# A change to a kernel

A Trainium2 kernel in raw Bass. Each change is traced through the code before it is run; then its result is given, and at the end why.

## The inputs

From the reference program:

~~~python
kernel_name = 'mk_cond_resid_d4_seqx_r8_c07b4d'
~~~

The reference program's inputs, by name, type and shape:

~~~text
x: float32 [32, 32, 256]
itok_B_1_198: int32 [32]
itok_B_0_6: int32 [32]
itok_Bx257_0_4111: int32 [32, 257]
itok_B_37_3939: int32 [32]
itok_B_0_15: int32 [32]
L0_cond_weights: float32 [200, 32, 32]
L1_cond_W: float32 [256, 256]
L1_cond_A: float32 [8, 16, 256]
L1_cond_Bm: float32 [8, 256, 16]
L1_cond_scalings: float32 [8]
L2_cond_Wq: float32 [256, 256]
L2_cond_Wk: float32 [128, 256]
L2_cond_Wv: float32 [128, 256]
L2_cond_Wo: float32 [256, 256]
L2_cond_q_norm_scale: float32 [32]
L2_cond_k_norm_scale: float32 [32]
L2_cond_k_blocks: float32 [4112, 4, 16, 32]
L2_cond_v_blocks: float32 [4112, 4, 16, 32]
L3_cond_W: float32 [16, 256, 256]
L3_cond_b: float32 [16, 256]
~~~

## The kernel

This version passes the check below. Parts that the changes do not touch are left out, as marked.

~~~python
from contextlib import ExitStack
import numpy as np
import concourse.bass as bass
from concourse import mybir
from concourse.alu_op_type import AluOpType as ALU
ACT = mybir.ActivationFunctionType
AX = mybir.AxisListType
F32 = mybir.dt.float32
BF16 = mybir.dt.bfloat16
I32 = mybir.dt.int32
P = 128
B, T, D = 32, 32, 256
KC = D // P
B4 = P // T
NT = B // B4
H, G, HD = 8, 4, 32
GS = H // G
KV = G * HD
BLOCK, WINDOW, NBLK = 16, 128, 257
# ... lines 20 to 24 left out
ADAPTERS, RANK = 8, 16
EXPERTS = 16
NCOND = 200
KEYS = 160
KB = KEYS - P
WB = 11
WROWS = WB * BLOCK
NU = 3
FLAT = B * WB
NW = 3
NWI = B * NW
NEW0 = 0
WIN0 = NEW0 + B * T
NROWS = WIN0 + NU * P * BLOCK
BIG = 1e30
TURN, PV = 6, 7
KEEP_O, PROJECT, KEEP_X3, LAYER3, RESULT = (PV + i for i in (1, 1, 2, 2, 3))
TAIL = RESULT + 1
# ... lines 43 to 49 stand in the diff
ROUND = 12582912.0
PI_SAFE = 3.1415925
EARLY = ("unit_seq", "unit_blk", "unit_row", "wr_seq", "wr_blk", "wr_row", "in_tile", "quad", "inv")
LATE = ("ident",)
# ... lines 54 to 89 left out
def program(nc, x, cond, adapter_idx, table, kv_lens, expert_ids, W0, W1, A1, B1, s1, Wq, Wk, Wv, Wo, q_norm, k_norm,
# ... lines 91 to 95 left out
    def sem(name):
        return ctx.enter_context(nc.semaphore(name))
    with ctx:
        kv_rows = nc.dram_tensor("kv_rows", [NROWS, 2 * KV], F32).ap()
        cst = sb("cst", [P, cols.width])
        def C(name, parts=P, a=0, b=None):
            lo, hi = cols.at[name]
            return cst[0:parts, lo + a:(hi if b is None else lo + b)]
        ident = C("ident")
        ones = sb("ones", [P, P])
        nat = sb("nat", [P, 2, 4, D])
# ... lines 107 to 109 left out
        WkvT = sb("WkvT", [P, KC, 2 * KV])
        WqT = sb("WqT", [P, KC, GS, KV])
        WoT = sb("WoT", [P, GS, D])
        BKV, BQ = natA, sb("BQ", [P, D])
        AT = sb("AT", [P, KC, P])
        BT = sb("BT", [P, D])
        xin = sb("xin", [P, NT, D])
        kvn = sb("kvn", [P, NT, 2 * KV])
        mixg = kvn[0:B, 0:4, :].rearrange("p n c -> p (n c)")
        mix = sb("mix", [P, NT, P])
        x1T = sb("x1T", [P, KC, B * T])
        x2T = sb("x2T", [P, KC, B * T])
        xaT = sb("xaT", [P, B * T])
        ksq = sb("ksq", [P, NT, KV])
# ... lines 124 to 148 left out
        tab_i = sb("tab_i", [P, 4], I32)
        tab = sb("tab", [P, 4])
        diag = sb("diag", [P, 4, P])
        hit = sb("hit", [P, B * WB])
        later = sb("later", [P, NWI])
        wr = sb("wr", [P, 4, BLOCK])
        bits_i = sb("bits_i", [P, 4], I32)
        bits = sb("bits", [P, 4])
        rows = sb("rows", [B, 3, WROWS])
        rowA = sb("rowA", [P, B], I32)
        rowB = sb("rowB", [P, NT], I32)
        scal = sb("scal", [P, 1])
# ... lines 161 to 174 left out
        VBD = xin[:, 0:4, :].rearrange("p n c -> p (n c)").rearrange("p (g b c) -> p g b c", g=2, b=B4)
        kvB = lambda g, c: kvB_own[:, g, c] if g < NT // 2 else xin[:, g, c]
        KT = sb("KT", [P, 2, B4, KEYS])
        QT = sb("QT", [P, NT, B4, GS * T])
# ... lines 179 to 186 left out
        PTB = sb("PTB", [P, 2, 2, P])
        oT = sb("oT", [P, 2, B4, GS, T])
        x3T = sb("x3T", [P, 2, KC, P])
        NE = 8
        We_own = sb("We", [P, NE // 2, KC, D])
        over_kvn = kvn[:, :, :].rearrange("p n c -> p (n c)").rearrange("p (e c o) -> p e c o", e=NE // 2, c=KC)
        We = lambda b: (We_own if b % NE < NE // 2 else over_kvn)[:, b % (NE // 2), :, :]
        be = sb("be", [P, 2, D])
        res = nat[:, :, 0, :]
# ... lines 196 to 211 stand in the diff
        s_bl = [sem(f"blocks_loaded{i}") for i in range(6)]
        s_perm = [sem(f"blocks_permuted{i}") for i in range(6)]
        s_winw = [sem(f"window_written{u}") for u in range(3)]
        s_neww = sem("new_rows_written")
        s_diag, s_brd, s_inr, s_cnt, s_val, s_nrow, s_rowf, s_rowT, s_rowi = (
            sem(n) for n in ("diagonals_ready", "blocks_broadcast", "writers_ready", "overwrites_counted", "valid_ready",
                             "new_row_found", "key_rows_ready", "key_rows_turned", "key_rows_int"))
        s_wt, s_wtA = sem("weights_turned_or_composed"), sem("weights_kept_act")
        s_w1i = sem("identity_added")
        s_mix, s_mixA = sem("mix_ready"), sem("mix_ready_act")
# ... lines 222 to 228 stand in the diff
        s_hi, s_dist, s_mask = sem("middles_ready"), sem("distances_ready"), sem("masks_ready")
        dist = lambda g: pr[:, g, 0, :, :] if g < 2 else \
            nat[:, g % 2, 1:4, :].rearrange("p m d -> p (m d)")[:, 0:B4 * KEYS].rearrange("p (b r) -> p b r", r=KEYS)
        s_kvA = [sem(f"kvA_loaded{i}") for i in range(B)]
        s_kvB = [sem(f"kvB_loaded{i}") for i in range(NT)]
        s_kt, s_kta, s_ktb = sem("k_turned"), sem("kA_kept"), sem("kB_kept")
        s_qtr, s_qt = sem("q_turned"), sem("qT_kept")
        s_vbd = sem("v_diagonal_ready")
        s_sc, s_mx, s_exp, s_ri, s_pn = (sem(n) for n in (
            "scores_ready", "max_ready", "exp_ready", "inverse_ready", "probs_ready"))
        s_pt, s_pts, s_pv, s_ot = sem("probs_turned"), sem("probs_kept"), sem("pv_done"), sem("o_kept")
        s_wo, s_x3, s_l3, s_res = sem("wo_done"), sem("x3_kept"), sem("layer3_done"), sem("result_ready")
        s_we = [sem(f"expert_loaded{i}") for i in range(NE)]
        s_be = [sem(f"expert_bias_loaded{i}") for i in range(2)]
        s_out = [sem(f"output_written{i}") for i in range(2)]
# ... lines 244 to 257 left out
        Q_BANK, Q_STEP = (5, 6, 1, 1), (4, 10, 14)
        def permutation(i):
            u, kv = LOADS[i]
            src = blk_src[i].rearrange("p (g o d) -> p g o d", g=G, o=BLOCK)
            return src, window[u].rearrange("p (o k g d) -> p k g o d", o=BLOCK, k=2, g=G)[:, kv, :, :, :]
        out_rows = out.rearrange("b t d -> (b t) d").rearrange("(n p) d -> n p d", p=P)
        @block.sync
        def _(sp):
# ... lines 266 to 278 stand in the diff
                    sp.wait_ge(s_perm[2 * u + kv], 1)
                r0 = WIN0 + u * P * BLOCK
                dst = kv_rows[r0:r0 + P * BLOCK, :].rearrange("(p o) c -> p (o c)", o=BLOCK)
                w = BLOCK * 2 * KV // parts
# ... lines 283 to 294 stand in the diff
            sp.wait_ge(s_ids, 16)
            def expert(b):
                g = b // B4
                if b >= NE:
                    sp.wait_ge(s_l3, (b - NE) // B4 + 1)
                if g >= 2 and b % B4 == 0:
                    sp.wait_ge(s_res, g - 1)
                if b == NE // 2:
                    sp.wait_ge(s_neww, 32)
# ... lines 304 to 311 left out
            for g in range(NT):
# ... lines 313 to 315 left out
                sp.wait_ge(s_res, g + 1)
                sp.dma_start(out_rows[g], res[:, g % 2, :]).then_inc(s_out[g % 2], 16)
# ... lines 318 to 321 left out
        def _(pool):
# ... lines 323 to 330 left out
            def link(ins):
                steps[0] += 1
                ins.then_inc(s_astep, 1)
                pool.wait_ge(s_astep, steps[0])
            ptt = pool.tensor_tensor
# ... lines 336 to 343 left out
            ptt(ang[:, :, 0, :], pos[:, :].unsqueeze(2).broadcast_to([P, NT, HD // 2]),
                C("inv").unsqueeze(1).broadcast_to([P, NT, HD // 2]), ALU.mult).then_inc(s_an, 1)
            pool.wait_ge(s_tidx, 1)
            table_1 = table.rearrange("b s -> (b s)").unsqueeze(1)
            for u in range(4):
                n = P if u < NU else NWI
                pool.indirect_dma_start(out=tab_i[0:n, u:u + 1], out_offset=None, in_=table_1,
                                        in_offset=bass.IndirectOffsetOnAxis(ap=tidx_i[0:n, u:u + 1], axis=0)).then_inc(s_tab[u], 16)
            def load_blocks(i):
                u, kv = LOADS[i]
# ... lines 354 to 360 stand in the diff
            link(ptt(hi[:, :], lens[:, 0:B], first[:, 0:B], ALU.subtract))
            link(pool.tensor_scalar(hi[:, :], hi[:, :], -1.0, (WINDOW - 1) / 2, ALU.mult, ALU.add))
            pool.tensor_scalar(hi[:, :], hi[:, :], C("in_tile"), None, ALU.subtract).then_inc(s_hi, 1)
            pool.wait_ge(s_wo_l, 16)
# ... lines 365 to 370 stand in the diff
                while landed[0] <= UNIT_OF[b]:
                    pool.wait_ge(s_winw[landed[0]], (16, 16, 64)[landed[0]])
                    landed[0] += 1
            def gather_b(g):
                if g == NT // 2:
                    pool.wait_ge(s_ss, 6)
                windows(B4 * g + B4 - 1)
                pool.indirect_dma_start(out=kvB(g, slice(0, 2 * KV)), out_offset=None, in_=written(B4 * g + B4 - 1),
# ... lines 379 to 386 stand in the diff
                    pool.wait_ge(s_winw[2], 64)
# ... lines 388 to 398 stand in the diff
                    g = n // B4
                    pool.wait_ge(s_kvB[g], 16)
                    if g == 0:
# ... lines 402 to 404 left out
                    pool.tensor_tensor(VBD[:, g % 2, :, :],
                                       kvB(g, slice(KV, 2 * KV)).unsqueeze(1).broadcast_to([P, B4, KV]),
                                       C("quad").unsqueeze(2).broadcast_to([P, B4, KV]), ALU.mult).then_inc(s_vbd, 1)
                if n >= 2:
                    k = n - 2
                    pool.wait_ge(s_ri, k + 1)
                    pool.tensor_tensor(prB[:, k // B4 % 2, :, k % B4, :], pr[:, k // B4 % 2, :, k % B4, P:KEYS],
                                       ri[:, k % 8, :].unsqueeze(2).broadcast_to([P, 2, KB]), ALU.mult).then_inc(s_pb, 1)
                while nxt < min(B, n + AHEAD):
                    gather_a(nxt)
                    nxt += 1
# ... lines 416 to 427 stand in the diff
            act.dma_start(nat[:, :, 3, :], Wo.rearrange("(c p) d -> p c d", p=P)).then_inc(s_wo_l, 16)
            act.wait_ge(s_set, 3)
            act.activation(warm[:, 0:1], eps[:, 0:1], ACT.Sin)
            def keep(nth, dst, src):
                act.wait_ge(s_wt, nth)
                act.copy(dst, src).then_inc(s_wtA, 1)
            square = lambda j: bank[j][:, :].rearrange("p (c o) -> p c o", c=2)
            def distance(g, j):
# ... lines 436 to 442 stand in the diff
                for c in range(KC):
                    act.wait_ge(s_l0, 2 * h + c + 1)
                    act.copy(x1T[:, c, 512 * h:512 * h + 512], bank[((5, 6), (4, 0))[h][c]][:, :]).then_inc(s_x1A, 1)
            act.wait_ge(s_mixz, 1)
            act.wait_ge(s_mixt, 1)
            for h in range(2):
# ... lines 449 to 470 stand in the diff
                src, dst = permutation(i)
                act.wait_ge(s_bl[i], 16)
                if i == 2:
                    for j in range(2):
                        act.wait_ge(s_perm[j], 1)
                if i == 4:
                    act.wait_ge(s_winw[0], 16)
                act.copy(dst, src).then_inc(s_perm[i], 1)
            permute(0)
            permute(1)
# ... lines 481 to 491 stand in the diff
                               bias=eps[:, 0:1], scale=1.0 / HD).then_inc(s_rt2, 1)
            def keep_qn(t):
                act.wait_ge(s_qp, t + 1)
                if t == 0:
                    act.wait_ge(s_perm[2], 1)
                b_ = bank[(5, 6, 0, 7)[t]][:, :].rearrange("p (j c) -> p j c", j=2)
                act.copy(qn[:, 2 * t:2 * t + 2, :], b_).then_inc(s_qk, 1)
                act.activation(xin[:, 2 * t:2 * t + 2, :], b_, ACT.Square).then_inc(s_qk, 1)
            def root_q(h):
                act.wait_ge(s_ss, h + 3)
                act.activation(rstd[:, 2 * h:2 * h + 2, :], ssq[:, 2 * h:2 * h + 2, :], ACT.Sqrt,
# ... lines 503 to 530 stand in the diff
            keep(6, W1T[:, :, :], square(1))
            keep(7, BT[:, :], bank[2][:, 0:D])
            root_q(1)
            keep_qn(2)
            keep(8, WoT[:, :, :], bank[3][:, :].rearrange("p (c o) -> p c o", c=2))
# ... lines 536 to 540 left out
            def keep_ka(g):
# ... lines 542 to 544 left out
                act.copy(KT[:, g % 2, :, 0:P], bank[1][:, :].rearrange("p (b r) -> p b r", b=B4)).then_inc(s_kta, 1)
            def keep_kb(g):
# ... lines 547 to 549 left out
                act.copy(KT[:, g % 2, :, P:KEYS], bank[1][:, 0:P].rearrange("p (b r) -> p b r", b=B4)).then_inc(s_ktb, 1)
            def keep_probs(seq):
# ... lines 552 to 562 left out
                act.copy(dst, bank[5 + seq % 2][:, 0:2 * P].rearrange("p (u r) -> p u r", u=2)).then_inc(s_pts, 1)
            keep_ka(0)
            keep_kb(0)
            for n in range(B + TURN):
# ... lines 567 to 575 left out
                                       accum_out=rs[:, n % 8, u:u + 1]).then_inc(s_exp, 1)
                if n == 0:
# ... lines 578 to 585 stand in the diff
                    keep_kb(n // B4 + 1)
                if n in Q_STEP:
                    keep_q(1 + Q_STEP.index(n))
                g = n // B4 + 2
                if g < NT:
# ... lines 591 to 599 left out
        def _(dve):
            ix = [0]
            def step(ins):
                ix[0] += 1
                ins.then_inc(s_ix, 1)
                dve.wait_ge(s_ix, ix[0])
            tt, ts, stt, cp = dve.tensor_tensor, dve.tensor_scalar, dve.scalar_tensor_tensor, dve.tensor_copy
# ... lines 607 to 621 left out
            step(dve.tensor_reduce(pick[:, 3:4], sel[:, 3, 0:B], AX.X, ALU.add))
            tt(tidx[:, 0:3], pick[:, 0:3], C("unit_blk"), ALU.add)
            step(ts(tidx[:, 3:4], pick[:, 3:4], C("wr_blk"), float(SLOTS - 1), ALU.add, ALU.min))
            step(ts(tidx[:, 0:3], tidx[:, 0:3], float(SLOTS - 1), None, ALU.min))
            tt(tidx_i[:, 0:3], tidx[:, 0:3], C("unit_row"), ALU.add).then_inc(s_ix, 1)
            tt(tidx_i[:, 3:4], tidx[:, 3:4], C("wr_row"), ALU.add).then_inc(s_ix, 1)
# ... lines 628 to 638 stand in the diff
            nstep = [0]
            def nlink(ins):
# ... lines 641 to 643 left out
            def norm_rotate(j, i, n0, nt, nh, heads, sq, cosp, sinp, ss, rr, scaled, sin_done, done):
                tiles = slice(n0, n0 + nt)
# ... lines 646 to 652 stand in the diff
                    nlink(dve.reciprocal(rr[:, tiles, :], rr[:, tiles, :]))
                    tt(heads, heads, rr[:, tiles, :].unsqueeze(3).broadcast_to(whole), ALU.mult).then_inc(scaled, 1)
                def cosines():
                    dve.wait_ge(scaled, i + 1)
                    nlink(tt(cosp, heads, table_of(0), ALU.mult))
                def sines():
                    tt(sinp, heads, table_of(1), ALU.mult).then_inc(sin_done, 1)
                def add_halves():
                    e0, e1 = slice(0, HD // 2), slice(HD // 2, HD)
                    dve.wait_ge(sin_done, i + 1)
                    tt(heads[:, :, :, e0], cosp[:, :, :, e0], sinp[:, :, :, e1], ALU.add).then_inc(s_nstep, 1)
                    tt(heads[:, :, :, e1], cosp[:, :, :, e1], sinp[:, :, :, e0], ALU.add).then_inc(s_nstep, 1)
                    nstep[0] += 2
                    dve.wait_ge(s_nstep, nstep[0])
                    dve.sem_inc(done, 1)
                return sums, scale, cosines, sines, add_halves
            k_part = [norm_rotate(1, h, 4 * h, 4, G, k_heads(h), k_sq(h), k_sq(h), k_sin(h), ssk, rstdk, s_kn, s_ksin, s_kready)
# ... lines 670 to 672 left out
            SUMS, BY_ROOT, COS, SIN, ADD = range(5)
            Q_PARTS = {1: (6, 7), 2: (8, 9), **{3 + k: (10 + k,) for k in range(1, 5)}, **{7 + k: (15 + k,) for k in range(1, 5)}}
            dve.wait_ge(s_mixg, 16)
            step(ts(mixg[:, 0:T * T:T + 1], mixg[:, 0:T * T:T + 1], 1.0, None, ALU.add))
            dve.transpose(xaT[0:T, :], mixg.rearrange("b (c d) -> b d c", c=T)).then_inc(s_mixt, 1)
            dve.wait_ge(s_mixt, 1)
            dve.wait_ge(s_cst, 16)
            dve.wait_ge(s_mixz, 1)
# ... lines 681 to 688 stand in the diff
            step(ts(turns[:, :, 0, :], ang[:, :, 0, :], float(1 / (2 * np.pi)), ROUND, ALU.mult, ALU.add))
            cp(ang[:, :, 1, :], ang[:, :, 0, :]).then_inc(s_ix, 1)
            ix[0] += 1
            step(ts(turns[:, :, 1, :], ang[:, :, 0, :], float(1 / (2 * np.pi)), 0.25, ALU.mult, ALU.add))
            step(ts(turns[:, :, 1, :], turns[:, :, 1, :], ROUND, None, ALU.add))
            step(ts(turns[:, :, :, :], turns[:, :, :, :], ROUND, None, ALU.subtract))
# ... lines 695 to 698 left out
            ts(ang[:, :, :, :], ang[:, :, :, :], PI_SAFE, -PI_SAFE, ALU.min, ALU.max).then_inc(s_an, 1)
# ... lines 700 to 702 left out
            step(ts(wr[0:NWI, 1, :], wr[0:NWI, 0, :], 0.0, None, ALU.is_ge))
            def scale_down(h):
                dve.wait_ge(s_xa, h + 1)
                tt(xaT[:, 512 * h:512 * h + 512].rearrange("p (b t) -> p b t", t=T),
                   bank[5 + h][:, :].rearrange("p (b t) -> p b t", t=T),
                   amask[:, 16 * h:16 * h + 16].unsqueeze(2).broadcast_to([P, 16, T]), ALU.mult).then_inc(s_xas, 1)
# ... lines 709 to 723 stand in the diff
            for k in (1, 2, 3):
                ts(bits_i[0:B, k:k + 1], bits_i[0:B, 0:1], 1 << k, None, ALU.bitwise_and).then_inc(s_ix, 1)
            ix[0] += 3
            dve.wait_ge(s_ix, ix[0])
            step(ts(bits_i[0:B, 0:1], bits_i[0:B, 0:1], 1, None, ALU.bitwise_and))
            step(cp(bits[0:B, :], bits_i[0:B, :]))
            for k in (1, 2, 3):
                ts(bits[0:B, k:k + 1], bits[0:B, k:k + 1], 1.0 / (1 << k), None, ALU.mult).then_inc(s_ix, 1)
            ix[0] += 3
            dve.wait_ge(s_ix, ix[0])
            dve.wait_ge(s_norms, 32)
            step(ts(ns[:, :, 0, :], ns[:, :, 0, :], 1.0, None, ALU.add))
            step(cp(ns[:, :, 1, :], ns[:, :, 0, :]))
            step(ts(ns[:, :, 1, HD // 2:HD], ns[:, :, 1, HD // 2:HD], -1.0, None, ALU.mult))
            def rotations(j):
                for k in range(2):
                    for hf in range(2):
# ... lines 741 to 777 stand in the diff
                dve.wait_ge(s_exp, 2 * n + 2)
                dve.reciprocal(ri[:, n % 8, :], rs[:, n % 8, :]).then_inc(s_ri, 1)
                dve.wait_ge(s_ri, n + 1)
                for u in range(2):
                    e_ = pr[:, n // B4 % 2, u, n % B4, 0:P]
                    ts(e_, e_, ri[:, n % 8, u:u + 1], None, ALU.mult).then_inc(s_pn, 1)
            for n in range(B + TAIL):
                if n < B:
# ... lines 786 to 789 left out
                    for u in range(2):
                        dve.wait_ge(s_sc, 2 * n + u + 1)
                        dve.tensor_tensor_reduce(S[:, n % 2, u, :], bank[2 + (2 * n + u) % 3][:, 0:KEYS], mask[:, n, :],
                                                 -SCALE, 3e38, ALU.add, ALU.min, nb[:, n % 4, u:u + 1]).then_inc(s_mx, 1)
                k = n - KEEP_X3
                if 0 <= k < B and k % B4 == B4 - 1:
# ... lines 796 to 801 left out
                    tt(x3T[:, g % 2, :, :], bank[7][:, 0:D].rearrange("p (c r) -> p c r", c=KC),
                       x2T[:, :, g * P:(g + 1) * P], ALU.add).then_inc(s_x3, 1)
                k = n - KEEP_O
                if 0 <= k < B and k % B4 == B4 - 1:
# ... lines 806 to 808 left out
                        dve.wait_ge(s_wo, g - 1)
                    cp(oT[:, g % 2, :, :, :].rearrange("p b s t -> p b (s t)"),
# ... lines 811 to 816 stand in the diff
                    masks(n // B4 + 1)
                k = n - RESULT
                if 0 <= k < B and k % B4 == B4 - 1:
# ... lines 820 to 824 left out
                    tt(res[:, g % 2, :], bank[7][:, D:2 * D], be[:, g % 2, :], ALU.add).then_inc(s_res, 1)
        @block.tensor
        def _(pe):
            mm, tr = pe.matmul, pe.transpose
            pe.wait_ge(s_cst, 16)
            def turn_square(j, src, m, waits):
                for s, v in waits:
                    pe.wait_ge(s, v)
                for kc in range(KC):
                    for oc in range(KC):
                        c0 = kc * D + oc * P
                        i_ = tr(bank[j][:, c0:c0 + P], src[:, oc, m, kc * P:(kc + 1) * P], ident)
                i_.then_inc(s_wt, 1)
            def mix_down(h):
                pe.wait_ge(s_mix, 2 * h + 2)
                pe.wait_ge(s_mixA, 2 * h + 2)
# ... lines 841 to 847 stand in the diff
                                mix[:, 4 * h + t, :], start=True, stop=True)
# ... lines 849 to 860 stand in the diff
                    c0 = u * P if u < NU else FLAT
                    i_ = mm(bank[7][0:NWI, c0:c0 + n], ones[0:n, 0:NWI], diag[0:n, u, 0:n], start=True, stop=True)
                i_.then_inc(s_brd, 1)
            def count_overwrites():
                pe.wait_ge(s_inr, 2)
                mm(bank[7][0:NWI, 448:448 + BLOCK], later[0:NWI, :], wr[0:NWI, 2, :], start=True, stop=True).then_inc(s_cnt, 1)
            def find_new_rows():
                pe.wait_ge(s_val, 1)
                hits = hit[0:NWI, :].rearrange("p (b j) -> p b j", j=WB)
                for j in range(WB):
                    i_ = mm(bank[7][0:B, j * BLOCK:(j + 1) * BLOCK], hits[:, :, j], wr[0:NWI, 3, :], start=True, stop=True)
                i_.then_inc(s_nrow, 1)
            def compose(j, at, src):
                for dc in range(KC):
                    for oc in range(KC):
                        mm(bank[j][:, dc * D:(dc + 1) * D], nat[:, oc, 0, dc * P:(dc + 1) * P], src(oc),
                           start=(oc == 0), stop=(oc == KC - 1))
                for oc in range(KC):
                    i_ = mm(bank[at][:, 0:D], natB[:, oc, :], src(oc), start=(oc == 0), stop=(oc == KC - 1))
                i_.then_inc(s_wt, 1)
            def layer1(k):
                oc, h = k % 2, k // 2
                if k == 0:
                    pe.wait_ge(s_wtA, 10)
                if k < 2:
                    pe.wait_ge(s_qk, NT)
                else:
                    pe.wait_ge(s_x2, k - 1)
                o = bank[(0, 7)[k % 2]]
# ... lines 890 to 903 stand in the diff
                    pe.wait_ge(s_wtA, 8)
                if i == 3:
                    pe.wait_ge(s_rowi, 5)
                for t in (2 * i, 2 * i + 1):
                    o = bank[(5, 6, 0, 7)[i]][:, (t % 2) * D:(t % 2) * D + D]
                    for kc in range(KC):
                        mm(o, x1T[:, kc, t * P:(t + 1) * P], WqT[:, kc, :, :].rearrange("p s c -> p (s c)"), start=(kc == 0), stop=False)
# ... lines 911 to 947 stand in the diff
            i_.then_inc(s_wt, 1)
            pe.wait_ge(s_wop, KC)
            for s in range(GS):
                for oc in range(KC):
                    c0 = s * D + oc * P
                    i_ = tr(bank[3][:, c0:c0 + P],
                            wo_s[:, oc, s * KV:(s + 1) * KV], ident)
            i_.then_inc(s_wt, 1)
            def turn_ka(g):
                if g >= 1:
                    pe.wait_ge(s_ktb, g)
                else:
                    pe.wait_ge(s_wtA, 11)
# ... lines 961 to 963 left out
                for j in range(B4):
                    b = B4 * g + j
                    pe.wait_ge(s_kvA[b], 16)
                    i_ = tr(bank[1][:, j * P:(j + 1) * P], kvA(b, slice(0, KV)), ident)
                i_.then_inc(s_kt, 1)
# ... lines 969 to 972 left out
            def scores(n):
# ... lines 974 to 978 left out
                for u in range(2):
# ... lines 980 to 982 left out
                    for k in range(2):
                        h = slice(HD * (2 * u + k), HD * (2 * u + k) + HD)
                        i_ = mm(bank[2 + i % 3][GS * T * k:GS * T * k + GS * T, 0:KEYS], QT[h, g, j, :], KT[h, g % 2, j, :],
                                start=True, stop=True)
                    i_.then_inc(s_sc, 1)
            def turn_probs(seq):
# ... lines 989 to 997 left out
                for u in range(2):
                    src = prB[:, g % 2, u, :, :].rearrange("p b r -> p (b r)") if j == 0 else pr[:, g % 2, u, j - 1, 0:P]
                    i_ = tr(bank[5 + seq % 2][:, u * P:(u + 1) * P], src, ident)
                i_.then_inc(s_pt, 1)
            def pv(n):
# ... lines 1003 to 1010 left out
                for k in range(G):
# ... lines 1012 to 1015 left out
                    i_ = mm(o, VBD[:, g % 2, j, HD * k:HD * k + HD], PTB[:, g % 2, k // 2, c], start=False, stop=True)
                i_.then_inc(s_pv, 1)
            def project(g):
# ... lines 1019 to 1023 left out
                for oc in range(KC):
                    for s in range(GS):
                        i_ = mm(bank[7][:, oc * P:(oc + 1) * P], WoT[:, s, oc * P:(oc + 1) * P], oT[:, g % 2, :, s, :],
                                start=(s == 0), stop=(s == GS - 1))
                i_.then_inc(s_wo, 1)
            def layer3(g):
# ... lines 1030 to 1033 left out
                for j in range(B4):
                    b = B4 * g + j
                    pe.wait_ge(s_we[b % NE], 16 * (b // NE + 1))
                    for kc in range(KC):
                        i_ = mm(o[T * j:T * j + T, :], x3T[:, g % 2, kc, T * j:T * j + T], We(b)[:, kc, :],
                                start=False, stop=(kc == KC - 1), skip_group_check=True)
                i_.then_inc(s_l3, 1)
            def turn_q(i):
                pe.wait_ge(s_qready, i + 1)
                for j in range(2):
                    for c in range(GS):
                        i_ = tr(bank[Q_BANK[i]][:, j * D + c * P:j * D + c * P + P],
# ... lines 1046 to 1100 left out
~~~

## The check

Each version is built for the chip and then run in the instruction-level simulator with its race detector on. The run must end, and the outputs must be finite and agree with the reference within bounds. A version can fail by a data race, a semaphore race, a deadlock, NaN or inf, wrong values, a read of memory that it has not written, or a refusal by the build. The simulator fills memory that was never written with NaN and refuses most reads of bytes that still belong to an earlier tile. The race detector takes semaphore waits and drains, with what follows from them, as order. Queue order serves between TensorE's matmuls and transposes, except in the row-tile case below; on another engine it does not order a compute instruction's write after an earlier compute instruction's read, whatever the distance. It also counts as data races, when nothing orders them, two engines on one PSUM bank and 32-partition quadrant, reads included; two matmuls from different row tiles of one tiling mode into one bank and quadrant; and two Pool instructions in which different Q7 cores both read or both write the same 16 partitions, the cores being counted from each operand's start partition. A wait on an engine's compute instruction covers its earlier compute instructions. Most reads of SBUF or PSUM bytes last written under another tensor's name are refused, padding included.

## Change 1, to the kernel above

~~~diff
--- before.py
+++ after.py
@@ -43,7 +43,7 @@
 AHEAD = 10
 FIRST = 8
 X2_STEP = (1, 3, 6)
-LAST_UNIT = 4
+LAST_UNIT = (3, 4)
 TWO_PI_HI = 6.28125
 TWO_PI_MID = 0.0019350051879882812
 TWO_PI_LO = 2 * np.pi - TWO_PI_HI - TWO_PI_MID
@@ -196,16 +196,16 @@
         over_kvA = kvA_own[:, :, :].rearrange("p b c -> p (b c)").rearrange("p (i c) -> p i c", i=2)
         flat = lambda t: t.rearrange("p i c -> p (i c)")
         blk_src = [blk[:, 0, :], blk[:, 1, :], blk[:, 2, :], over_kvA[:, 1, :],
-                   flat(QT[:, :, :, :].rearrange("p n b c -> p n (b c)")), flat(We_own[:, :, :, :].rearrange("p e c o -> p e (c o)"))]
+                   flat(kvn[:, :, :]), flat(We_own[:, :, :, :].rearrange("p e c o -> p e (c o)"))]
         window = [flat(blkp[:, :, :]), flat(blk[:, 0:2, :]), flat(blkp[:, :, :])]
         bank = [ctx.enter_context(nc.psum_tensor(f"bank{i}", [P, 512], F32)) for i in range(8)]
         s_cst0 = sem("cst_early_loaded")
         s_cst, s_lens, s_cond, s_adp, s_ids, s_x = (sem(f"{n}_loaded") for n in ("cst", "lens", "cond", "adp", "ids", "x"))
-        s_scal, s_norms, s_wo_l, s_wop = (sem(n) for n in ("scal_loaded", "norms_loaded", "wo_loaded", "wo_permuted"))
-        s_w1, s_ab, s_kvw, s_qw = sem("w1_loaded"), sem("ab_loaded"), sem("kvw_loaded"), sem("qw_loaded")
+        s_norms, s_wo_l, s_wop = (sem(n) for n in ("norms_loaded", "wo_loaded", "wo_permuted"))
+        s_w1, s_ab, s_bb, s_kvw, s_qw = (sem(f"{n}_loaded") for n in ("w1", "a1", "b1", "kvw", "qw"))
         s_set = sem("constants_set")
         s_ix = sem("index_step")
-        s_tidx, s_tabf = sem("table_index_ready"), sem("table_as_float")
+        s_tidx = sem("table_index_ready")
         s_tab = [sem(f"table_read{u}") for u in range(4)]
         s_mixg, s_mixt, s_mixz = sem("mix_gathered"), sem("mix_turned"), sem("mix_zeroed")
         s_kn, s_ksin, s_qn, s_qsin, s_pb = (sem(n) for n in ("k_scaled", "k_sines_ready", "q_scaled", "q_sines_ready", "tail_probs_ready"))
@@ -222,7 +222,7 @@
         s_l0, s_x1A = sem("mix_done"), sem("x1_kept")
         s_xa, s_xas, s_l1, s_x2 = sem("down_done"), sem("down_kept"), sem("layer1_done"), sem("x2_kept")
         s_am = sem("adapter_mask_ready")
-        s_kvp, s_kvk, s_qp, s_qk = sem("kv_projected"), sem("kv_kept"), sem("q_projected"), sem("q_kept")
+        s_kvp, s_kvk, s_vk, s_qp, s_qk = (sem(n) for n in ("kv_projected", "k_kept", "v_kept", "q_projected", "q_kept"))
         s_an, s_tr, s_rt, s_astep = sem("angles_ready"), sem("trig_ready"), sem("rotation_ready"), sem("angle_step")
         s_ss, s_rt2, s_nstep, s_kready, s_qready = (
             sem(n) for n in ("sums_ready", "roots_ready", "norm_step", "k_ready", "q_ready"))
@@ -266,13 +266,13 @@
             sp.dma_start(cond_i[:, :], cond.unsqueeze(1)).then_inc(s_cond, 16)
             sp.dma_start(lens_i[:, 0:B], kv_lens.partition_broadcast(P)).then_inc(s_lens, 16)
             sp.dma_start(cst[:, 0:cols.early], consts[:, 0:cols.early]).then_inc(s_cst0, 16)
-            sp.dma_start(nat[:, :, 0, :], W1.rearrange("(c p) d -> p c d", p=P)).then_inc(s_w1, 16)
             for j in range(2):
                 sp.dma_start(xin[:, 4 * j:4 * j + 4, :],
                              x.rearrange("b c t -> (b c) t").rearrange("(n p) t -> p n t", p=P)[:, 4 * j:4 * j + 4, :]) \
                     .then_inc(s_x, 16)
             sp.dma_start(nat[:, 0, 2, :], Wk).then_inc(s_kvw, 16)
             sp.dma_start(nat[:, 1, 2, :], Wv).then_inc(s_kvw, 16)
+            sp.dma_start(nat[:, :, 0, :], W1.rearrange("(c p) d -> p c d", p=P)).then_inc(s_w1, 16)
             sp.dma_start(nat[:, :, 1, :], Wq.rearrange("(c p) d -> p c d", p=P)).then_inc(s_qw, 16)
             def write_window(u, parts):
                 for kv in range(2):
@@ -283,12 +283,13 @@
                 for q in range(parts):
                     sp.dma_start(dst[:, q * w:(q + 1) * w], window[u][:, q * w:(q + 1) * w]).then_inc(s_winw[u], 16)
             write_window(0, 1)
-            write_window(1, 1)
             for h in range(2):
                 sp.wait_ge(s_kready, h + 1)
+                sp.wait_ge(s_vk, h + 1)
                 r0 = NEW0 + 4 * h * P
                 sp.dma_start(kv_rows[r0:r0 + 4 * P, :].rearrange("(j p) c -> p j c", p=P),
                              kvn[:, 4 * h:4 * h + 4, :]).then_inc(s_neww, 16)
+            write_window(1, 1)
             for b in range(FIRST):
                 sp.wait_ge(s_kvA[b], 16)
             write_window(2, 4)
@@ -354,7 +355,7 @@
                 pool.wait_ge(s_tab[u], 16)
                 pool.indirect_dma_start(out=blk_src[i], out_offset=None, in_=(pool_k, pool_v)[kv],
                                         in_offset=bass.IndirectOffsetOnAxis(ap=tab_i[:, u:u + 1], axis=0)).then_inc(s_bl[i], 16)
-            for i in range(5):
+            for i in range(4):
                 load_blocks(i)
             pool.wait_ge(s_ix, 2)
             pool.wait_ge(s_cst0, 16)
@@ -365,6 +366,15 @@
             for oc in range(KC):
                 pool.tensor_copy(wo_s[:, oc, :].rearrange("p (s g d) -> p g s d", s=GS, g=G),
                                  nat[:, oc, 3, :].rearrange("p (g s d) -> p g s d", g=G, s=GS)).then_inc(s_wop, 1)
+            pool.wait_ge(s_rowf, 1)
+            a, w = 1, WROWS
+            for k in (3, 2, 1, 0):
+                w -= 1 << k
+                link(ptt(rows[:, 2, 0:w], rows[:, a, (1 << k):(1 << k) + w], rows[:, a, 0:w], ALU.subtract))
+                link(pool.scalar_tensor_tensor(rows[:, 1 - a, 0:w], rows[:, 2, 0:w], bits[0:B, k:k + 1], rows[:, a, 0:w], ALU.mult, ALU.add))
+                a = 1 - a
+            assert a == 1
+            pool.sem_inc(s_rowf, 1)
             landed = [0]
             written = lambda b: kv_rows[0:WIN0 + (UNIT_OF[b] + 1) * P * BLOCK, :]
             def windows(b):
@@ -379,8 +389,6 @@
                                         in_offset=bass.IndirectOffsetOnAxis(ap=rowB[:, g:g + 1], axis=0)) \
                     .then_inc(s_kvB[g], 16)
             def gather_a(b):
-                if b % B4 == 0:
-                    gather_b(b // B4)
                 if b == B // 4:
                     pool.wait_ge(s_perm[3], 1)
                 if b == B // 2:
@@ -388,11 +396,14 @@
                 windows(b)
                 pool.indirect_dma_start(out=kvA(b, slice(0, 2 * KV)), out_offset=None, in_=written(b),
                                         in_offset=bass.IndirectOffsetOnAxis(ap=rowA[:, b:b + 1], axis=0)).then_inc(s_kvA[b], 16)
+                if b % B4 == B4 - 1:
+                    gather_b(b // B4)
             pool.wait_ge(s_rowi, 5)
             pool.wait_ge(s_neww, 32)
             for b in range(FIRST):
                 gather_a(b)
-            load_blocks(5)
+            for i in (4, 5):
+                load_blocks(i)
             nxt = FIRST
             for n in range(B + 2):
                 if n % B4 == 3 and n // B4 < NT:
@@ -416,12 +427,13 @@
         @block.scalar
         def _(act):
             act.dma_start(cst[:, cols.early:], consts[:, cols.early:]).then_inc(s_cst, 16)
+            act.wait_ge(s_x, 32)
             act.dma_start(natA[:, :], A1.rearrange("n r d -> (n r) d")).then_inc(s_ab, 16)
             for oc in range(KC):
                 act.dma_start(natB[:, oc, :].rearrange("p (n r) -> p n r", r=RANK),
-                              B1[:, oc * P:(oc + 1) * P, :].rearrange("n o r -> o n r")).then_inc(s_ab, 16)
+                              B1[:, oc * P:(oc + 1) * P, :].rearrange("n o r -> o n r")).then_inc(s_bb, 16)
             act.dma_start(adp_i[:, :], adapter_idx.partition_broadcast(P)).then_inc(s_adp, 16)
-            act.dma_start(scal[:, :], s1.unsqueeze(1).broadcast_to([ADAPTERS, RANK])).then_inc(s_scal, 16)
+            act.dma_start(scal[:, :], s1.unsqueeze(1).broadcast_to([ADAPTERS, RANK])).then_inc(s_adp, 16)
             for j, w in enumerate((q_norm, k_norm)):
                 act.dma_start(ns[:, j, 0, :], w.partition_broadcast(P)).then_inc(s_norms, 16)
             act.dma_start(ids_i[:, :], expert_ids.unsqueeze(0)).then_inc(s_ids, 16)
@@ -436,7 +448,6 @@
                 act.activation(dist(g)[:, j, :], C("iota", P, 0, KEYS), ACT.Square, bias=hi[:, B4 * g + j:B4 * g + j + 1]) \
                     .then_inc(s_dist, 1)
             def distances(g):
-                act.wait_ge(s_hi, 1)
                 for j in range(B4):
                     distance(g, j)
             def keep_x1(h):
@@ -449,22 +460,22 @@
                 for q in (1, 3):
                     dst, src = mix_part(h, q)
                     act.copy(dst, src).then_inc(s_mixA, 1)
-            keep(1, AT[:, :, :], bank[3][:, 0:D].rearrange("p (c o) -> p c o", c=KC))
-            keep(2, WkvT[:, :, :], square(0))
+            keep(1, WkvT[:, :, :], square(0))
+            keep_x1(0)
+            keep_x1(1)
+            for u in range(4):
+                n = P if u < NU else NWI
+                act.wait_ge(s_tab[u], 16)
+                act.copy(tab[0:n, u:u + 1], tab_i[0:n, u:u + 1]).then_inc(s_diag, 1)
+            keep(2, AT[:, :, :], bank[3][:, 0:D].rearrange("p (c o) -> p c o", c=KC))
             act.wait_ge(s_wt, 3)
             for kc in range(KC):
                 act.copy(WqT[:, kc, :, :].rearrange("p s (g d) -> p s g d", g=G),
                          bank[2][:, kc * D:(kc + 1) * D].rearrange("p (g s d) -> p s g d", g=G, s=GS)).then_inc(s_wtA, 1)
             for u in range(4):
                 n = P if u < NU else NWI
-                act.wait_ge(s_tab[u], 16)
-                act.copy(tab[0:n, u:u + 1], tab_i[0:n, u:u + 1]).then_inc(s_tabf, 1)
-            for u in range(4):
-                n = P if u < NU else NWI
-                act.wait_ge(s_tabf, u + 1)
+                act.wait_ge(s_diag, u + 1)
                 act.activation(diag[0:n, u, 0:n], C("ident", n, 0, n), ACT.Copy, scale=tab[0:n, u:u + 1]).then_inc(s_diag, 1)
-                if u % 2:
-                    keep_x1(u // 2)
             keep(4, WkvT[:, :, :], square(1))
             keep(4, BKV[:, :], bank[3][:, 0:D])
             def permute(i):
@@ -481,11 +492,14 @@
             act.wait_ge(s_an, 2)
             act.activation(trig[:, :, :, :], ang[:, :, :, :], ACT.Sin).then_inc(s_tr, 1)
             act.activation(warm[:, 0:1], eps[:, 0:1], ACT.Sqrt)
-            def keep_kv(t):
-                act.wait_ge(s_kvp, t + 1)
-                b_ = bank[1 + t][:, :].rearrange("p (j c) -> p j c", j=2)
-                act.copy(kvn[:, 2 * t:2 * t + 2, :], b_).then_inc(s_kvk, 1)
-                act.activation(ksq[:, 2 * t:2 * t + 2, :], b_[:, :, 0:KV], ACT.Square).then_inc(s_kvk, 1)
+            def keep_k(i):
+                act.wait_ge(s_kvp, i + 1)
+                b_ = bank[1 + i][:, :].rearrange("p (t c) -> p t c", t=4)
+                act.activation(ksq[:, 4 * i:4 * i + 4, :], b_, ACT.Square).then_inc(s_kvk, 1)
+                act.copy(kvn[:, 4 * i:4 * i + 4, 0:KV], b_).then_inc(s_kvk, 1)
+            def keep_v(i):
+                act.wait_ge(s_kvp, i + 3)
+                act.copy(kvn[:, 4 * i:4 * i + 4, KV:2 * KV], bank[3 + i][:, :].rearrange("p (t c) -> p t c", t=4)).then_inc(s_vk, 1)
             def root_k(h):
                 act.wait_ge(s_ss, h + 1)
                 act.activation(rstdk[:, 4 * h:4 * h + 4, :], ssk[:, 4 * h:4 * h + 4, :], ACT.Sqrt,
@@ -503,28 +517,27 @@
                                bias=eps[:, 0:1], scale=1.0 / HD).then_inc(s_rt2, 1)
             def keep_q(i):
                 act.wait_ge(s_qtr, i + 1)
-                if i == 0:
-                    act.wait_ge(s_perm[4], 1)
                 for j in range(2):
                     act.copy(QT[:, 2 * i + j, :, :].rearrange("p b (s t) -> p s b t", s=GS),
                              bank[Q_BANK[i]][:, j * D:j * D + D].rearrange("p (s b t) -> p s b t", s=GS, b=B4)).then_inc(s_qt, 1)
             def keep_x2(k):
                 act.wait_ge(s_l1, k + 1)
                 act.copy(x2T[:, k % 2, 512 * (k // 2):512 * (k // 2) + 512], bank[(0, 7)[k % 2]][:, :]).then_inc(s_x2, 1)
+            keep_k(0)
             act.wait_ge(s_cst0, 16)
+            act.wait_ge(s_hi, 1)
+            distance(0, 0)
+            root_k(0)
             permute(2)
-            keep_kv(0)
+            keep_k(1)
+            for j in (1, 2, 3):
+                distance(0, j)
+            root_k(1)
+            keep_v(0)
+            keep_v(1)
             permute(3)
-            distances(0)
-            keep_kv(1)
-            root_k(0)
-            distances(1)
-            keep_kv(2)
-            keep_kv(3)
-            root_k(1)
             keep(5, WqT[:, :, :, :].rearrange("p k s c -> p k (s c)"), square(0))
             keep(5, BQ[:, :], bank[5][:, 0:D])
-            permute(4)
             keep_qn(0)
             root_q(0)
             keep_qn(1)
@@ -578,8 +591,10 @@
                     keep_x2(0)
                 if n in X2_STEP:
                     keep_x2(1 + X2_STEP.index(n))
-                if n == LAST_UNIT:
-                    permute(5)
+                if n == 0:
+                    distances(1)
+                if n in LAST_UNIT:
+                    permute(4 + LAST_UNIT.index(n))
                 if n % B4 == 1 and n // B4 + 1 < NT:
                     keep_ka(n // B4 + 1)
                 if n % B4 == 2 and n // B4 + 1 < NT:
@@ -628,11 +643,6 @@
             ix[0] += 2
             dve.wait_ge(s_ix, ix[0])
             dve.sem_inc(s_tidx, 1)
-            dve.wait_ge(s_w1, 16)
-            dve.wait_ge(s_cst, 16)
-            for oc in range(KC):
-                w_ = nat[:, oc, 0, oc * P:(oc + 1) * P]
-                tt(w_, w_, ident, ALU.add).then_inc(s_w1i, 1)
             def masks(g):
                 dve.wait_ge(s_dist, B4 * (g + 1))
                 ts(mask[:, B4 * g:B4 * g + B4, :], dist(g), (WINDOW / 2) ** 2, -BIG, ALU.is_ge, ALU.mult).then_inc(s_mask, 1)
@@ -646,7 +656,7 @@
                 whole = [P, nt, nh, HD]
                 table_of = lambda k: rot[:, j, k, tiles, :].unsqueeze(2).broadcast_to(whole)
                 def sums():
-                    dve.wait_ge(s_kvk if j else s_qk, n0 + nt)
+                    dve.wait_ge(s_kvk if j else s_qk, 2 * i + 2)
                     dve.tensor_reduce(ss[:, tiles, :], sq, AX.X, ALU.add).then_inc(s_ss, 1)
                 def scale():
                     dve.wait_ge(s_rt2, i + 1 if j else i + 3)
@@ -681,8 +691,11 @@
             for h in range(2):
                 for q in (0, 2):
                     cp(*mix_part(h, q)).then_inc(s_mix, 1)
-            dve.wait_ge(s_adp, 16)
-            dve.wait_ge(s_scal, 16)
+            dve.wait_ge(s_w1, 16)
+            for oc in range(KC):
+                w_ = nat[:, oc, 0, oc * P:(oc + 1) * P]
+                tt(w_, w_, ident, ALU.add).then_inc(s_w1i, 1)
+            dve.wait_ge(s_adp, 32)
             step(cp(amask[:, :], adp_i[:, :]))
             ts(amask[:, :], amask[:, :], C("adapter"), scal[:, 0:1], ALU.is_equal, ALU.mult).then_inc(s_am, 1)
             dve.wait_ge(s_an, 1)
@@ -709,15 +722,6 @@
             dve.wait_ge(s_am, 1)
             step(stt(wr[0:NWI, 2, :], wr[0:NWI, 0, :], float(T - 1), wr[0:NWI, 1, :], ALU.is_le, ALU.mult))
             step(ts(wr[0:NWI, 0, :], wr[0:NWI, 0, :], C("wr_new", NWI), None, ALU.add))
-            dve.wait_ge(s_brd, 1)
-            stt(later[0:NWI, :], bank[7][0:NWI, B * WB:B * WB + NWI], tab[0:NWI, 3:4], C("later", NWI),
-                ALU.is_equal, ALU.mult).then_inc(s_inr, 1)
-            ts(hit[0:NWI, :], bank[7][0:NWI, 0:B * WB], tab[0:NWI, 3:4], None, ALU.is_equal).then_inc(s_inr, 1)
-            scale_down(0)
-            scale_down(1)
-            dve.wait_ge(s_cnt, 1)
-            step(stt(wr[0:NWI, 1, :], bank[7][0:NWI, 448:448 + BLOCK], 0.0, wr[0:NWI, 2, :], ALU.is_equal, ALU.mult))
-            tt(wr[0:NWI, 3, :], wr[0:NWI, 1, :], wr[0:NWI, 0, :], ALU.mult).then_inc(s_val, 1)
             step(tt(sel[0:B, 1, 0:B], slot[0:B, 1, 0:B], C("ident", B, 0, B), ALU.mult))
             step(dve.tensor_reduce(pick[0:B, 5:6], sel[0:B, 1, 0:B], AX.X, ALU.add))
             step(cp(bits_i[0:B, 0:1], pick[0:B, 5:6]))
@@ -741,37 +745,36 @@
                         e = slice(HD // 2 * hf, HD // 2 * hf + HD // 2)
                         tt(rot[:, j, k, :, e], trig[:, :, 1 - k, :],
                            ns[:, j, k, e].unsqueeze(1).broadcast_to([P, NT, HD // 2]), ALU.mult).then_inc(s_rt, 1)
+            dve.wait_ge(s_brd, 1)
+            stt(later[0:NWI, :], bank[7][0:NWI, B * WB:B * WB + NWI], tab[0:NWI, 3:4], C("later", NWI),
+                ALU.is_equal, ALU.mult).then_inc(s_inr, 1)
+            ts(hit[0:NWI, :], bank[7][0:NWI, 0:B * WB], tab[0:NWI, 3:4], None, ALU.is_equal).then_inc(s_inr, 1)
+            scale_down(0)
+            dve.wait_ge(s_cnt, 1)
+            step(stt(wr[0:NWI, 1, :], bank[7][0:NWI, 448:448 + BLOCK], 0.0, wr[0:NWI, 2, :], ALU.is_equal, ALU.mult))
+            tt(wr[0:NWI, 3, :], wr[0:NWI, 1, :], wr[0:NWI, 0, :], ALU.mult).then_inc(s_val, 1)
             dve.wait_ge(s_tr, 1)
             rotations(1)
-            dve.wait_ge(s_rt, 4)
+            scale_down(1)
+            rotations(0)
+            dve.wait_ge(s_rt, 8)
+            k_part[0][SUMS]()
             dve.wait_ge(s_nrow, 1)
             step(stt(rows[:, 0, :], bank[7][0:B, 0:WROWS], 0.0, C("win_row", B), ALU.is_equal, ALU.mult))
-            step(tt(rows[:, 1, :], rows[:, 0, :], bank[7][0:B, 0:WROWS], ALU.add))
-            a, w = 1, WROWS
-            for k in (3, 2, 1, 0):
-                w -= 1 << k
-                step(tt(rows[:, 2, 0:w], rows[:, a, (1 << k):(1 << k) + w], rows[:, a, 0:w], ALU.subtract))
-                step(stt(rows[:, 1 - a, 0:w], rows[:, 2, 0:w], bits[0:B, k:k + 1], rows[:, a, 0:w], ALU.mult, ALU.add))
-                a = 1 - a
-            assert a == 1
-            dve.sem_inc(s_rowf, 1)
-            k_part[0][SUMS]()
-            rotations(0)
-            dve.wait_ge(s_rt, 8)
+            tt(rows[:, 1, :], rows[:, 0, :], bank[7][0:B, 0:WROWS], ALU.add).then_inc(s_rowf, 1)
             for part in (BY_ROOT, COS, SIN, ADD):
                 k_part[0][part]()
+            for part in (SUMS, BY_ROOT, COS, SIN, ADD):
+                k_part[1][part]()
             dve.wait_ge(s_rowT, 1)
             ts(rowA[:, :], bank[7][:, 200:200 + B], 1.0, None, ALU.subtract).then_inc(s_rowi, 1)
             for q in range(B4):
                 ts(rowB[T * q:T * q + T, :], bank[7][0:KB, 240:240 + B].rearrange("p (n b) -> p n b", b=B4)[:, :, q],
                    1.0, None, ALU.subtract).then_inc(s_rowi, 1)
-            for part in (SUMS, BY_ROOT, COS, SIN, ADD):
-                k_part[1][part]()
             masks(0)
             for part in (SUMS, BY_ROOT, COS, SIN, ADD):
                 q_part[0][part]()
             q_part[1][SUMS]()
-            masks(1)
             q_part[2][SUMS]()
             q_part[3][SUMS]()
             def normalise(n):
@@ -811,6 +814,8 @@
                        bank[0][:, 0:D].rearrange("p (b c) -> p b c", b=B4)).then_inc(s_ot, 1)
                 if 2 <= n < B + 2:
                     normalise(n - 2)
+                if n == 1:
+                    masks(1)
                 for part in Q_PARTS.get(n, ()):
                     q_part[part // 5][part % 5]()
                 if n % B4 == 1 and n // B4 >= 1 and n // B4 + 1 < NT:
@@ -841,7 +846,7 @@
                 if h == 0:
                     pe.wait_ge(s_x, 32)
                 else:
-                    pe.wait_ge(s_wtA, 2)
+                    pe.wait_ge(s_wtA, 1)
                 for c in range(KC):
                     for t in range(4):
                         i_ = mm(bank[(5, 6, 4, 0)[2 * h + c]][:, t * P:(t + 1) * P], xin[:, 4 * h + t, c * P:(c + 1) * P],
@@ -849,12 +854,12 @@
                     i_.then_inc(s_l0, 1)
             def down(h):
                 pe.wait_ge(s_x1A, 2 * (h + 1))
-                pe.wait_ge(s_wtA, 1)
+                pe.wait_ge(s_wtA, 2)
                 for kc in range(KC):
                     i_ = mm(bank[5 + h][:, :], AT[:, kc, :], x1T[:, kc, 512 * h:512 * h + 512], start=(kc == 0), stop=(kc == KC - 1))
                 i_.then_inc(s_xa, 1)
             def broadcast_blocks():
-                pe.wait_ge(s_diag, 4)
+                pe.wait_ge(s_diag, 8)
                 pe.wait_ge(s_set, 3)
                 for u in range(4):
                     n = min(P, FLAT - u * P) if u < NU else NWI
@@ -890,14 +895,15 @@
                 for kc in range(KC):
                     mm(o[:, :], W1T[:, kc, oc * P:(oc + 1) * P], x1T[:, kc, 512 * h:512 * h + 512], start=(kc == 0), stop=False)
                 mm(o[:, :], BT[:, oc * P:(oc + 1) * P], xaT[:, 512 * h:512 * h + 512], start=False, stop=True).then_inc(s_l1, 1)
-            def project_kv(i):
-                if i % 2 == 0:
-                    pe.wait_ge(s_xas, i // 2 + 1)
-                for t in (2 * i, 2 * i + 1):
-                    o = bank[1 + i][:, (t % 2) * D:(t % 2) * D + D]
+            def project_kv(v, i):
+                pe.wait_ge(s_xas, i + 1)
+                w = slice(KV * v, KV * v + KV)
+                for t in range(4):
+                    o = bank[1 + 2 * v + i][:, t * KV:t * KV + KV]
+                    tile = slice((4 * i + t) * P, (4 * i + t + 1) * P)
                     for kc in range(KC):
-                        mm(o, x1T[:, kc, t * P:(t + 1) * P], WkvT[:, kc, :], start=(kc == 0), stop=False)
-                    i_ = mm(o, xaT[:, t * P:(t + 1) * P], BKV[:, :], start=False, stop=True)
+                        mm(o, x1T[:, kc, tile], WkvT[:, kc, w], start=(kc == 0), stop=False)
+                    i_ = mm(o, xaT[:, tile], BKV[:, w], start=False, stop=True)
                 i_.then_inc(s_kvp, 1)
             def project_q(i):
                 if i == 0:
@@ -911,37 +917,37 @@
                     i_ = mm(o, xaT[:, t * P:(t + 1) * P], BQ[:, :], start=False, stop=True)
                 i_.then_inc(s_qp, 1)
             def turn_rows():
-                pe.wait_ge(s_rowf, 1)
+                pe.wait_ge(s_rowf, 2)
                 tr(bank[7][:, 200:200 + B], rows[:, 1, 0:P], ident[0:B, 0:B])
                 tr(bank[7][0:KB, 240:240 + B], rows[:, 1, P:KEYS], ident[0:B, 0:B]).then_inc(s_rowT, 1)
-            pe.wait_ge(s_ab, 48)
+            turn_square(0, nat, 2, [(s_kvw, 32)])
+            mix_down(0)
+            mix_down(1)
+            pe.wait_ge(s_ab, 16)
             for kc in range(KC):
                 i_ = tr(bank[3][:, kc * P:(kc + 1) * P], natA[:, kc * P:(kc + 1) * P], ident)
             i_.then_inc(s_wt, 1)
-            turn_square(0, nat, 2, [(s_kvw, 32)])
             turn_square(2, nat, 1, [(s_qw, 16)])
-            mix_down(0)
-            mix_down(1)
             pe.wait_ge(s_w1i, KC)
             pe.wait_ge(s_wtA, 2)
+            pe.wait_ge(s_bb, 32)
             compose(1, 3, lambda oc: WkvT[:, oc, :])
             broadcast_blocks()
             down(0)
+            count_overwrites()
             down(1)
             pe.wait_ge(s_wtA, 6)
-            project_kv(0)
-            count_overwrites()
+            project_kv(0, 0)
             find_new_rows()
-            project_kv(1)
-            project_kv(2)
+            project_kv(0, 1)
+            project_kv(1, 0)
+            project_kv(1, 1)
+            compose(0, 5, lambda oc: WqT[:, oc, :, :].rearrange("p s c -> p (s c)"))
             turn_rows()
-            project_kv(3)
-            pe.wait_ge(s_xas, 2)
-            pe.wait_ge(s_x1A, 4)
-            compose(0, 5, lambda oc: WqT[:, oc, :, :].rearrange("p s c -> p (s c)"))
             project_q(0)
             project_q(1)
-            pe.wait_ge(s_kvk, NT)
+            pe.wait_ge(s_kvk, 4)
+            pe.wait_ge(s_vk, 2)
             turn_square(1, nat, 0, [])
             for oc in range(KC):
                 i_ = tr(bank[2][:, oc * P:(oc + 1) * P], natB[:, oc, :], ident)
~~~

### Trace

1. Hunks in order.
- `LAST_UNIT` becomes (3, 4).
- `blk_src[4]` moves from QT to kvn; `s_scal` and `s_tabf` go, `s_bb` and `s_vk` arrive.
- sync: the W1 load is later, the new-row writes wait `s_vk`, and `write_window(1, 1)` follows them.
- pool: four early block loads, then the row interpolation on `rows`; `gather_b` after its group; loads 4 and 5 after the first eight gathers.
- scalar: A1 waits for x; B1 uses `s_bb`, s1 uses `s_adp`; keeps reordered; tab copies count on `s_diag`; `keep_kv` is split into k and v; distances and permutes move.
- vector: identity add, overwrite logic, rotations, k parts and `masks(1)` move.
- tensor: prologue reordered, `project_kv(v, i)`, new waits.

2. Size and life of kvn as block buffer. kvn holds 8*256 = 2048 floats per partition; the old QT view held 8*4*64 = 2048. Can load 4 overwrite rows still being stored? Pool runs `pool.wait_ge(s_neww, 32)` before the gathers and the load. Those two stores wait `s_kready` (k halves) and `s_vk` (v halves), so all writes and reads of kvn are behind it. Can experts overwrite it before it is permuted? Experts 4 to 7 land in kvn, and their printed wait is only `s_neww` 32. However, sync runs `write_window(2, 4)` before `expert` is defined, and that waits `s_perm[2 * u + kv]`, which is `s_perm[4]` and `s_perm[5]`. Closed. `keep_q` rightly loses its `s_perm[4]` wait, QT being no longer a load target.

3. Could units deadlock? With 11 blocks a sequence, b = 0..10 end in unit 0, b = 11..22 in unit 1, and 23 on in unit 2 (taking the order from FLAT; the table itself is left out). The first eight gathers and `gather_b(0)`, `gather_b(1)` need only `s_winw[0]`. Loads 4 and 5 follow with no dependence on the ScalarE loop. ScalarE permutes 4 at n = 3 and 5 at n = 4; window 2 follows; pool reaches b = 16, which waits `s_winw[2]` 64, at n = 7. Sequence 11 at n = 2 needs window 1, whose permutes 2 and 3 precede the loop. The chain runs forward.

4. PE start against ScalarE keeps. `s_wt`: Wk/Wv turn = 1, A = 2, Wq = 3, compose = 4. `s_wtA`: WkvT 1, AT 2, WqT 3 and 4, WkvT 5, BKV 6. `mix_down(1)` writes banks 4 and 0 after `s_wtA` 1, when bank 0 has been read. compose waits `s_wtA` 2, so bank 3 (AT) is free, and waits `s_bb` 32 for natB. BKV overwrites natA after `s_wt` 4, past the A transposes. `down(0)` overwrites bank 5 after `s_x1A` 2, and `down(1)` bank 6 after 4.

5. `project_kv`: banks 1, 2 for k and 3, 4 for v. Bank 1 (square), bank 2 (Wq) and bank 3 (BKV) are drained by `s_wtA` 6; bank 4 by `s_x1A` 4. Four 128-column groups fill one 512-column bank, each finished before the next `start`, so by the Trainium skill's PSUM page a cleared written-bit spoils no open sum. Counts: `s_kvp` 1, 2 serve `keep_k`, 3, 4 serve `keep_v`. `s_kvk` now ends at 4; `sums` waits 2*i+2, that is 2 and 4 for k and 2, 4, 6, 8 for q, equal to the old n0+nt for two-tile q parts. The later PE wait becomes `s_kvk` 4 and `s_vk` 2, covering banks 1 to 4 before reuse.

6. Is `s_diag` ambiguous, copies and activations both raising it? All eight come from ScalarE in queue order: copies 1 to 4, then activations 5 to 8. The activation for u waits u+1, always a copy. PE waits 8. VectorE reads tab only after `s_brd`, which lies behind that. `s_adp` is one pair of DMAs, waited at the full 32.

7. Cross-engine order on VectorE. It reaches `s_w1i` after mix work only; PE gives `s_brd`; VectorE raises `s_inr` to 2 before `scale_down(0)`; PE issues `down(0)` before `count_overwrites`, so `s_xa` 1 and then `s_cnt` both come. `find_new_rows` waits `s_val`, raised before `rotations(1)`. `scale_down(1)` waits `s_tr`, whose Sin needs `s_an` 2 and permutes 0 and 1, all independent of the second projection. `root_k(0)` needs the sums placed before `s_nrow`. No cycle. Bank 7 passes through `s_brd`, `s_inr`, `s_cnt`, `s_val`, `s_nrow` and `s_rowf` with each reader done first.

8. Interpolation on Pool. VectorE writes bits earlier (stepped), then rows 0 and 1, with `s_rowf` = 1 on the last. Pool waits 1, links every instruction, and raises `s_rowf` to 2; PE waits 2. Widths are 168, 164, 162 and 161, enough for 160 keys; a returns to 1. Pool raises the count only after its own wait, so value 1 means VectorE alone. All operands are SBUF and start at partition 0, so PSUM and core crossing do not arise. Is `pool.scalar_tensor_tensor` accepted with a pointer scalar? The Trainium skill does not say for this opcode; only the tensor_scalar and tensor_tensor neighbours are seen on Pool. This stays a residual risk.

9. Distances and masks. `s_dist` reaches 4 before the loop and 8 at n = 0, ahead of the group-2 distances placed lower in the same trip. `masks(1)` at VectorE n = 1 waits 8 and writes mask[4:8], first read at n = 4. The exp writing pr[:, 1] at n = 4 waits for a VectorE reduction issued after `masks(1)`, so the read of dist(1) is over. `s_hi` is waited once, before `distance(0, 0)`, and the `s_cst0` wait stands above it.

10. Late `write_window(1, 1)`. It reads blk[:, 0:2]; sequences from 16 on, wherever they lie, come after `windows(b)` has waited `s_winw[1]`, since unit 1 starts at b = 11. The definitions of `kvA`, `k_sin` and `qn` are left out, so their overlaps cannot be checked. Old gathers read only up to their own unit's rows, so a later window-1 store touches none of them.

11. `compose(0, 5)`: bank 0 was drained by `s_x1A` 4 (waited in `down(1)`), bank 5 by `s_xas`, 2 having been waited in `project_kv(0, 1)`. The removed waits are thus implied. `turn_rows` next waits on pool, whose earlier waits (`s_wo_l`, `s_tab`) are all early.

12. No fault was found. The riskiest new access is the block load into kvn; `pool.wait_ge(s_neww, 32)` closes it in front and `sp.wait_ge(s_perm[2 * u + kv], 1)` behind. What remains is the Pool opcode and the unseen overlays. A pass is forecast.

Verdict before the run: it passes the check (chance of passing: 77 in 100).

### Result

The version was refused by the build.

~~~text
ValueError: I-809: Engine Pool is invalid for TensorScalarPtr instruction. Must be DVE. A scalar_tensor_tensor runs only on the Vector engine (DVE), and the compiler refuses the program. Use nc.vector.scalar_tensor_tensor
  line 1104, in kernel: program(nc, *args)
  line 322, in program: @block.gpsimd
  line 374, in _: link(pool.scalar_tensor_tensor(rows[:, 1 - a, 0:w], rows[:, 2, 0:w], bits[0:B, k:k + 1], rows[:, a, 0:w], ALU.mult, ALU.add))
~~~

## Trying a fix

Step 8 left this opcode open as a residual risk. Message I-809 settles it: `link(pool.scalar_tensor_tensor(...))` becomes TensorScalarPtr, invalid on engine Pool. Pool's printed `tensor_scalar` with `C("in_tile")` and its `ptt` calls offer a two-instruction form that keeps the interpolation there.

~~~diff
--- before.py
+++ after.py
@@ -372,5 +372,6 @@
                 w -= 1 << k
                 link(ptt(rows[:, 2, 0:w], rows[:, a, (1 << k):(1 << k) + w], rows[:, a, 0:w], ALU.subtract))
-                link(pool.scalar_tensor_tensor(rows[:, 1 - a, 0:w], rows[:, 2, 0:w], bits[0:B, k:k + 1], rows[:, a, 0:w], ALU.mult, ALU.add))
+                link(pool.tensor_scalar(rows[:, 2, 0:w], rows[:, 2, 0:w], bits[0:B, k:k + 1], None, ALU.mult))
+                link(ptt(rows[:, 1 - a, 0:w], rows[:, 2, 0:w], rows[:, a, 0:w], ALU.add))
                 a = 1 - a
             assert a == 1
~~~

The product goes in place into `rows[:, 2]`, and the sum into `rows[:, 1 - a]`, so the values stay the same. Each new instruction is linked, which orders its read after the write before it; `steps` counts the four extra links by itself. `s_rowf` still ends at 2. The remaining risk is a fault hidden by the refusal, likely an overlay in left-out lines met by the later `write_window(1, 1)` or by the moved distances. A pass is more likely than not. Chance of passing: 77 in 100.

The patched version passed the check.

The run confirms that Pool builds both replacement instructions and that the moved block gives values the check accepts; the patched version was not run on a chip. The patch cures the fault for the check. It keeps the interpolation on Pool and gives up the fused form: four more linked instructions, each with a wait that its successor needs. No other printed Pool line has this opcode. The overlay risk was a guess at left-out lines.

## Why change 1 failed

The deciding rule comes from the message: a `scalar_tensor_tensor` runs only on the Vector engine. The refusal comes before any simulation, so the first run tested no ordering or value. Before the change the same arithmetic was protected by its engine: it stood as `step(stt(rows[:, 1 - a, 0:w], ...))`, an alias bound to `dve.scalar_tensor_tensor`.

On a chip. The build refuses this version, so no program exists and nothing reaches a chip.

The trace in hindsight. Step 8 asked "Is `pool.scalar_tensor_tensor` accepted with a pointer scalar?" and closed with "This stays a residual risk"; step 12 kept the opcode among what remains and still forecast a pass. The operands were checked for memory and start partition, but the opcode's engine was left open, and the question was tied to the pointer scalar, which the patched version shows to be harmless in `pool.tensor_scalar`.

The printed code gave a hint before the run: the `stt` alias belongs to `dve`, and the printed Pool instructions of the earlier kernel are `tensor_tensor`, `tensor_scalar`, `tensor_copy` and DMAs. The removed lines show the block leaving the Vector engine with its `stt`. That is evidence for doubt; the message settles it. Step 8's widths, 168, 164, 162 and 161, recount correctly from `WROWS` = 176, as do the `s_wtA` and `s_kvk` counts in steps 4 and 5.

To carry over. When a block of vector arithmetic moves from the Vector engine to Pool, check each opcode separately for the new engine: here `tensor_tensor` and `tensor_scalar` with a per-partition scalar could move, while the fused `scalar_tensor_tensor` could not.
